# A change to a kernel

A Trainium2 kernel in raw Bass. Each change is traced through the code before it is run; then its result is given, and at the end why.

## The inputs

From the reference program:

~~~python
kernel_name = 'mk_gnn_preln_d1_gnn_r8_646952'
_drawn_inputs = setup_inputs
def setup_inputs(seed: int=0):
    np.random.seed(seed)
    _w = jnp.asarray
    def _rec_inputs():
        import jax
        import jax.numpy as jnp
        _gk = jax.random.key(seed)
        x = -0.000202 + 1 * jax.random.normal(jax.random.fold_in(_gk, 1), (12500, 64), jnp.float32)
        src = jax.random.randint(jax.random.fold_in(_gk, 2), (200000,), 0, 12500, jnp.int32)
        dst = jax.random.randint(jax.random.fold_in(_gk, 3), (200000,), 0, 12500, jnp.int32)
        _o = jnp.argsort(dst, stable=True)
        src = src[_o]
        dst = dst[_o]
        edge_attr_64 = -8.16379e-05 + 0.999858 * jax.random.normal(jax.random.fold_in(_gk, 12), (200000, 64), jnp.float32)
        return (x, src, dst, edge_attr_64)
    x, src, dst, edge_attr_64 = _rec_inputs()
    def _L0_gnn_setup():
        import jax, jax.numpy as jnp
        import numpy as np
        N_NODES = 12500
        N_EDGES = 200000
        IN_SIZE = 64
        OUT_SIZE = 64
        N_HEADS = 2
        NEG_SLOPE = 0.2
        BN_EPS = 1e-05
        key = jax.random.key(seed)
        ks = jax.random.split(key, 8)
        atom = jax.random.normal(ks[0], (N_NODES, IN_SIZE), dtype=jnp.float32)
        bond = jax.random.normal(ks[1], (N_EDGES, IN_SIZE), dtype=jnp.float32)
        W = jax.random.normal(ks[2], (IN_SIZE, OUT_SIZE * N_HEADS), dtype=jnp.float32) * 0.1
        attn_l = jax.random.normal(ks[3], (N_HEADS, OUT_SIZE), dtype=jnp.float32) * 0.1
        attn_r = jax.random.normal(ks[4], (N_HEADS, OUT_SIZE), dtype=jnp.float32) * 0.1
        bn_gamma = jnp.ones((OUT_SIZE,), dtype=jnp.float32)
        bn_beta = jnp.zeros((OUT_SIZE,), dtype=jnp.float32)
        src = jax.random.randint(ks[5], (N_EDGES,), 0, N_NODES, dtype=jnp.int32)
        dst = jax.random.randint(ks[6], (N_EDGES,), 0, N_NODES, dtype=jnp.int32)
        return {'atom': atom, 'bond': bond, 'W': W, 'attn_l': attn_l, 'attn_r': attn_r, 'bn_gamma': bn_gamma, 'bn_beta': bn_beta, 'src': src, 'dst': dst}
    _L0_gnn_all = _L0_gnn_setup()
    _L0_gnn_in = {k: v for k, v in _L0_gnn_all.items() if k in ('W', 'attn_l', 'attn_r', 'bn_gamma', 'bn_beta')}
    del _L0_gnn_all
    return {'x': x, 'src': src, 'dst': dst, 'edge_attr_64': edge_attr_64, 'L0_gnn_W': _L0_gnn_in['W'], 'L0_gnn_attn_l': _L0_gnn_in['attn_l'], 'L0_gnn_attn_r': _L0_gnn_in['attn_r'], 'L0_gnn_bn_gamma': _L0_gnn_in['bn_gamma'], 'L0_gnn_bn_beta': _L0_gnn_in['bn_beta']}
def setup_inputs(seed=0):
    import zlib
    import numpy as np
    out = dict(_drawn_inputs(seed))
    spreads = {'L0_gnn_bn_gamma': (1.0, 0.2), 'L0_gnn_bn_beta': (0.0, 0.1)}
    factors = {}
    for name, (base, spread) in spreads.items():
        noise = np.random.default_rng([zlib.crc32(name.encode()), seed]).standard_normal(out[name].shape)
        drawn = base * np.exp(spread * noise) if base else spread * noise
        out[name] = jnp.asarray(drawn.astype(out[name].dtype))
    for name, factor in factors.items():
        out[name] = (out[name] * factor).astype(out[name].dtype)
    return out
~~~

## The kernel

This version passes the check below. Parts that the changes do not touch are left out, as marked.

~~~python
import concourse.bass as bass
from concourse import mybir
from contextlib import ExitStack
N, E, F, H = 12500, 200000, 64, 2
P = 128
EPP = 2
GROUP = P * EPP
WIN = 32
CG = 16
CT = CG * EPP
NQ = 4
GQ, TQ = CG // NQ, CT // NQ
# ... lines 13 to 18 left out
NGP = NCH * CG
# ... lines 20 to 30 left out
NACC = N + WIN
NP_, NB = 125, 100
assert NP_ * NB == N
PS = (0, 112, 125)
EW_ROWS = 12512
F1 = F + 1
BIG = 1.0e37
NEG_SLOPE, LN_EPS, BN_EPS = 0.2, 1e-5, 1e-5
BP = 96
GT = 125
SROW = H + H * (F + 1)
assert E % GT == 0 and N % GT == 0
NR = 2
ZBL = NP_ * NR
NZ = N // ZBL
assert NZ * ZBL == N
LAG = 2
BN6 = 6
PRE = NZ - 6
NH = N // EPP
# ... lines 51 to 76 left out
    return [(EPP - 1, CG - 1)] if (m + 1) * ROW_SHARE // ROW_SPAN > m * ROW_SHARE // ROW_SPAN else []
ROW_CHUNKS = [c for c in range(NCH) if row_tiles(c)]
def rows_of_tile(c, j, g):
    return min(P, E - (c * CG + g) * GROUP - j * P)
def rows_due(n):
    return sum(rows_of_tile(c, *row_tiles(c)[0]) for c in ROW_CHUNKS[n % ROW_BUFS:n + 1:ROW_BUFS])
ZIN = NZ - 1
def z_upto(c):
    return max(0, min(c - LAG + 1 + 2 * (c == NCH - 1), ZIN))
def gnn_kernel(nc, x, src, dst, ea, w_l, gb_l, src_l, src_q, src_c, dst_l, dst_pad, dst_n, dst_r, base_l, base_q, base_o, ea_t, out):
    f32, i32, u8 = mybir.dt.float32, mybir.dt.int32, mybir.dt.uint8
    ALU, ACT, AX = mybir.AluOpType, mybir.ActivationFunctionType, mybir.AxisListType
    def view(ap, dims, off=0):
        return bass.AP(ap.tensor, ap.offset + off, [list(ap.ap[0])] + [list(d) for d in dims])
    with ExitStack() as ctx:
        def sb(name, shape, dt=f32):
            return ctx.enter_context(nc.sbuf_tensor(name, shape, dt))
        def sem(name):
            return ctx.enter_context(nc.semaphore(name))
        h_tab = nc.dram_tensor("h_tab", (N, FH), f32, kind="Internal").ap()
        er_tab = nc.dram_tensor("er_tab", ((EW_ROWS + WIN) * H,), f32, kind="Internal").ap()
# ... lines 98 to 103 stand in the diff
        work = sb("work", [P, XR + NZ * NR * F])
        assert XR <= NZ * NR * F and (NCH - 1) % 2 == 0 and EPP * NH == N
        gat = [view(work[:, :], [[CG * FH, EPP], [FH, CG], [1, FH]], i * XR) for i in range(2)]
        edge = [view(work[:, :], [[CG * F1, EPP], [F1, CG], [1, F1]], i * XR + GS) for i in range(2)]
        bt = [view(work[:, :], [[GROUP, CG // 2], [1, GROUP]], i * XR + GS + ES) for i in range(2)]
        xres = view(work[:, :], [[NR * F, NZ], [1, NR * F]], XR)
        zT = view(accf, [[NP_, NZ], [1, NP_]])
        Z_IN = NZ - 5
        HALF = F // H
        CP = P - HALF
        hT_cols = view(acc[CP:P, 0, :], [[NACC, H], [1, N]])
        onehot = sb("onehot", [P, CT, WIN])
        scaled = sb("scaled", [P, CT, H, WIN])
        ohT_i = sb("ohT_i", [P, NB4, GROUP], i32)
        ohT = ohT_i[:, :, :].bitcast(f32)
        srcI = sb("srcI", [P, NCH, EPP, CG], i32)
        rel_i = sb("rel_i", [P, NCH, EPP, CG], i32)
        rel = rel_i[:, :, :, :].bitcast(f32)
        er_run = sb("er_run", [P, NOG, WIN, H])
        er_idx = sb("er_idx", [P, NOG], i32)
        er_all = sb("er_all", [P, NOG * OWC])
# ... lines 125 to 134 left out
        ones = sb("ones", [P, P])
        iota_i = sb("iota_i", [P, WIN], i32)
# ... lines 137 to 145 left out
        wz = sb("wz", [F1, H, F1])
# ... lines 147 to 149 left out
        sdif = sb("sdif", [R2, GROUP])
        pT = sb("pT", [R2, GROUP])
# ... lines 152 to 159 left out
        bases = lanes[BP:BP + 1, 0:NGP].bitcast(i32)
# ... lines 161 to 164 left out
        head_in = sb("head_in", [1, H, CG + 1])
        carry = sb("carry", [R2, 2, R2])
        cin, cout = (carry[0:1, i, :].rearrange("p (h g) -> p h g", h=H) for i in range(2))
        cc = sb("cc", [R2, 2, R2])
        fmax = sb("fmax", [1, H, 1])
        fdif = sb("fdif", [1, H])
        fexp = sb("fexp", [1, H])
# ... lines 172 to 200 left out
        zrow = lend((EW_ROWS + WIN - N) * H)[0:1]
# ... lines 202 to 230 left out
        g_e, g_prod, g_s, g_diag, g_sb = piece(F1), piece(F), piece(H), piece(H, GT), piece(H, GT)
        g_mx, g_dif, g_ex, g_u = piece(H), piece(2 * H), piece(2 * H), piece(H, F1)
        g_old, g_new, g_init = piece(SROW), piece(SROW), piece(SROW)
        pt = [ctx.enter_context(nc.psum_tensor(f"pt{i}", [P, 512], f32)) for i in range(2)]
        p_s = ctx.enter_context(nc.psum_tensor("p_s", [P, 512], f32))
        p_m = ctx.enter_context(nc.psum_tensor("p_m", [P, 512], f32))
# ... lines 237 to 241 left out
        fb_ps = p_m[0:F1, 64:64 + H]
        tgt = p_m[:, 128:128 + NCH * NB4]
        iota = p_m[:, 512 - WIN:512]
# ... lines 245 to 320 left out
        open_diff = sem("open_diff")
        open_exp = sem("open_exp")
        open_all = sem("open_all")
        diff_ok = sem("diff_ok")
        p_ok = sem("p_ok")
        p_turned = sem("p_turned")
        scaled_ok = sem("scaled_ok")
# ... lines 328 to 347 left out
        q_ea = sem("q_ea")
        q_h = sem("q_h")
        q_er = sem("q_er")
        q_old = sem("q_old")
        q_diag = sem("q_diag")
        q_scores = sem("q_scores")
        q_diff = sem("q_diff")
        q_exp = sem("q_exp")
        q_terms = sem("q_terms")
        q_sum = sem("q_sum")
        q_new = sem("q_new")
        q_stored = sem("q_stored")
        q_free = sem("q_free")
        q_state_in = sem("q_state_in")
        q_state_turned = sem("q_state_turned")
        q_state_ok = sem("q_state_ok")
        q_done = sem("q_done")
        r_steps = sem("r_steps")
        r_made = sem("r_made")
        r_ok = sem("r_ok")
        r_turned = sem("r_turned")
# ... lines 369 to 376 stand in the diff
            if c < NCH - 1:
                return [(0, 8), (8, CG)]
            return [(g, min(g + 4, groups_in(c))) for g in range(0, groups_in(c), 4)]
        def sum_home(c, g):
            if c < NCH - 1:
                return po[g // 8], (g % 8) * H * WIN
            return (po[0], po[1], pt[1], p_s)[g // 4], (g % 4) * H * WIN
        SUMS = 2 * (NCH - 1) + len(sums_of(NCH - 1))
        def tiles_of(c, k):
            return [(j, g) for g in range(k * GQ, (k + 1) * GQ) for j in range(EPP)
                    if (c * CG + g) * GROUP + j * P < E
                    and (j, g) not in row_tiles(c) + col_tiles(c)]
        def far_regs(c, o0, o1):
            return nc.values_load_multi_w_load_instructions(
                offs[c:c + 1, o0:o1], engines=[mybir.EngineType.SP], min_val=0, max_val=(N - 1) * FH * 4,
                skip_runtime_bounds_check_because="src and dst hold numbers of nodes")[1]
        col_batches = [(c, j, r0) for c in range(NCH) for j, g in col_tiles(c) for r0 in range(0, P, COL_BATCH)]
        assert len(col_batches) <= COL_ROUND * (NCH - COL_FIRST)
        def col_regs(c, o0, o1, which):
            return nc.values_load_multi_w_load_instructions(
                coffs[c:c + 1, o0:o1], engines=[which], min_val=0, max_val=N - 1,
                skip_runtime_bounds_check_because="src and dst hold numbers of nodes")[1]
        h_bytes = h_tab.rearrange("n f -> (n f)").bitcast(u8)
        def gathers_upto(c, k):
            return sum(len(tiles_of(i, k)) for i in range(c % 2, c + 1, 2))
        def if_flag(eng, which):
            eng.wait_ge(flag_ok, 1)
            r = nc.values_load(flag, engines=[which], min_val=0, max_val=1)
# ... lines 405 to 408 left out
        def z_turned(b):
            return z_bank(b)[:, NR * H * F1:NR * H * F1 + NP_]
# ... lines 411 to 425 left out
        def _(sp):
            sp.dma_start(srcI[:, 0:RAW], src_l[:, 0:RAW]).then_inc(src0_in, 16)
            sp.dma_start(srcI[:, RAW:NCH], src_l[:, RAW:NCH]).then_inc(src_in, 16)
            sp.dma_start(drw_i[0:RP], bass.AP(dst_pad.tensor, 1, [[GROUP, RP], [RP * GROUP, RG], [1, GW]])).then_inc(drw_in, 16)
# ... lines 430 to 442 left out
            sp.dma_start(bases[:, :], base_l.rearrange("(p e) -> p e", p=1)).then_inc(bases_in, 16)
            sp.dma_start(base_b, bass.AP(base_l.tensor, 0, [[0, P], [1, NGP]])).then_inc(base_in, 16)
            for a in range(CG // NB4):
                sp.dma_start(base_4[a * WIN:(a + 1) * WIN].rearrange("p c b -> p (c b)"),
                             bass.AP(base_q.tensor, a * NCH * NB4, [[0, WIN], [1, NCH * NB4]])).then_inc(base_in, 16)
# ... lines 448 to 459 left out
            for p0, p1 in zip(PS, PS[1:]):
                sp.dma_start(er_tab[0:N * H].rearrange("(p b) -> p b", b=NB * H)[p0:p1],
                             er[p0:p1].rearrange("p b h -> p (b h)")).then_inc(ertab_in, 16)
            sp.dma_start(er_tab[N * H:(EW_ROWS + WIN) * H].rearrange("(p e) -> p e", p=1), zrow[:, :]).then_inc(ertab_in, 16)
# ... lines 464 to 468 left out
            def load_rows(c, part):
                b0 = sum(BATCHES) * (c - ROW_FIRST + 1) + part * BATCHES[0]
                for n, r0 in batches[b0:b0 + BATCHES[part]]:
                    if n >= ROW_BUFS:
                        sp.wait_ge(e_ok, NQ * (ROW_CHUNKS[n - ROW_BUFS] + 1))
                    for p, r in enumerate(far_regs(ROW_CHUNKS[n], r0, r0 + BATCH), r0):
                        sp.dma_start(row_tile[p:p + 1, n % ROW_BUFS, :].bitcast(u8),
                                     h_bytes[bass.ds(r, FH * 4)].rearrange("(o f) -> o f", o=1)
# ... lines 477 to 486 left out
            for c in range(1, NCH):
# ... lines 488 to 493 left out
                if c >= ROW_FIRST - 1:
                    sp.wait_ge(p_turned, c)
                    load_rows(c, 1)
            sp.wait_ge(zT_ok, Z_IN)
            sp.dma_start(zT[F:P, 0:Z_IN, :], view(acc[0:F, 1, :], [[NP_, Z_IN], [1, NP_]])).then_inc(z_packed, 16)
# ... lines 499 to 503 left out
            with if_flag(sp, ENG.SP):
                sp.wait_ge(q_init, 1)
                sp.dma_start(state_tab.rearrange("(p b) c -> p b c", p=GT), view(g_init, [[0, N // GT], [1, SROW]])
                             ).then_inc(q_cleared, 16)
                with sp.Fori(0, E // GT) as i:
                    sp.wait_ge(q_free, i + 1)
                    for t, sm, a in ((g_src, q_src, src), (g_dst, q_dst, dst)):
                        sp.dma_start(t, a[bass.ds(i * GT, GT)].rearrange("(p o) -> p o", o=1)).then_inc(sm, 16)
                    row = dst[bass.ds(i * GT, GT)]
                    sp.dma_start(g_row_i, row.rearrange("(o e) -> o e", o=1).broadcast_to([GT, GT])).then_inc(q_row, 16)
                    sp.dma_start(g_ea, ea[bass.ds(i * GT, GT), :]).then_inc(q_ea, 16)
                sp.wait_ge(q_free, E // GT + 1)
                with sp.Fori(0, N // GT) as b:
                    sp.wait_ge(q_state_turned, b + 1)
                    sp.dma_start(g_old, state_tab[bass.ds(b * GT, GT), :]).then_inc(q_state_in, 16)
# ... lines 519 to 524 left out
        def _(pool):
            nc.gpsimd.iota(part_i[:, :], [[1, 1]], base=0, channel_multiplier=1).then_inc(const_ok, 1)
            nc.gpsimd.memset(ident[:, :], 0.0).then_inc(const_ok, 1)
            nc.gpsimd.iota(iota_i[:, :], [[1, WIN]], base=0, channel_multiplier=0).then_inc(const_ok, 1)
            pool.wait_ge(const_ok, 3)
            nc.gpsimd.affine_select(out=ident[:, :], in_=ident[:, :], compare_op=ALU.not_equal, fill=1.0, base=0,
                                    pattern=[[-1, P]], channel_multiplier=1).then_inc(ident_ok, 1)
            nc.gpsimd.iota(due_all[:, 0:NCH - LAG - 1], [[ZBL, NCH - LAG - 1]], base=ZBL, channel_multiplier=0
                           ).then_inc(const_ok, 1)
            c = NCH - 1
            nc.gpsimd.iota(due_all[:, c - LAG:c - LAG + 1], [[0, 1]], base=ZBL * z_upto(c), channel_multiplier=0
                           ).then_inc(const_ok, 1)
            def keep_step(c, at):
                if c >= LEAD:
                    keep_step_late(c, at)
                elif c == RAW + 2:
                    if at == 7:
                        pool.wait_ge(sums_made, 2 * (c - 2))
                    elif at == 16:
                        pool.wait_ge(p_turned, c - 1)
                    elif at == 27:
                        pool.wait_ge(p_turned, c)
                elif c == RAW + 1:
                    if at == 4:
                        pool.wait_ge(scores_made, c - 2)
                    elif at == 11:
                        pool.wait_ge(p_turned, c - 2)
                    elif at == 19:
                        pool.wait_ge(sums_made, 2 * (c - 2))
                    elif at == 27:
                        pool.wait_ge(p_turned, c - 1)
                elif c == RAW:
                    if at == 15:
                        pool.wait_ge(own_turned, 1)
                    elif at == 22:
                        pool.wait_ge(er_added, 1)
                    elif at == 28:
                        pool.wait_ge(e_ok, NQ * RAW)
                elif c == RAW - 1 and 3 <= at <= 24 and at % 3 == 0:
                    pool.wait_ge(hT_ok, len(HT) - (25 - at) // 2)
            def keep_step_late(c, at):
                last = c == NCH - 1
                if at == 1:
                    pool.wait_ge(sums_made, 2 * (c - 1))
                elif at == (13 if last else 17):
                    pool.wait_ge(p_turned, c - (c == LEAD or last))
                elif last and at == 22:
                    pool.wait_ge(sums_made, 2 * c)
            def gather(c, k):
# ... lines 574 to 576 left out
                for n, (j, g) in enumerate(tiles_of(c, k), EPP * GQ * k):
                    keep_step(c, n)
                    row = gat[q][:, j, g, 0:F] if c < RAW else gat[q][:, j, g, :]
                    pool.indirect_dma_start(out=row, out_offset=None, in_=x if c < RAW else h_tab,
                                            in_offset=bass.IndirectOffsetOnAxis(ap=srcI[:, c, j, g:g + 1], axis=0)
# ... lines 582 to 590 left out
            for q in range(NOG):
                n = min(P, NGP - q * P)
                pool.indirect_dma_start(out=er_run[0:n, q].rearrange("p n h -> p (n h)"), out_offset=None, in_=er_runs,
                                        in_offset=bass.IndirectOffsetOnAxis(ap=er_idx[0:n, q:q + 1], axis=0)
# ... lines 595 to 601 left out
            with if_flag(pool, ENG.Pool):
# ... lines 603 to 605 left out
                at = bass.IndirectOffsetOnAxis
                pool.wait_ge(q_init, 1)
                nc.gpsimd.affine_select(out=g_below, in_=ones[0:GT, 0:GT], compare_op=ALU.is_gt, fill=0.0, base=0,
                                        pattern=[[-1, GT]], channel_multiplier=1).then_inc(q_free, 1)
                pool.wait_ge(q_cleared, 16)
                with pool.Fori(0, E // GT) as i:
                    wait_for(q_src, 16)
                    pool.indirect_dma_start(out=g_h, out_offset=None, in_=h_tab,
                                            in_offset=at(ap=g_src, axis=0)).then_inc(q_h, 16)
                    wait_for(q_dst, 16)
                    pool.indirect_dma_start(out=g_er, out_offset=None, in_=er_tab.rearrange("(n h) -> n h", h=H),
                                            in_offset=at(ap=g_dst, axis=0)).then_inc(q_er, 16)
                    pool.indirect_dma_start(out=g_old, out_offset=None, in_=state_tab,
                                            in_offset=at(ap=g_dst, axis=0)).then_inc(q_old, 16)
                    wait_for(q_new, 1)
                    pool.indirect_dma_start(out=state_tab, out_offset=at(ap=g_to, axis=0), in_=g_new, in_offset=None,
                                            bounds_check=N - 1, oob_is_err=False).then_inc(q_stored, 16)
# ... lines 623 to 625 left out
        def _(act):
# ... lines 627 to 678 left out
            for a, b in CLEAR[0:3]:
                nc.scalar.activation(accf[0:F1, a:b], view(zero1[0:F1, :], [[0, b - a]]), ACT.Copy).then_inc(acc_zeroed, 1)
# ... lines 681 to 685 left out
            for a, b in CLEAR[3:]:
                nc.scalar.activation(accf[0:F1, a:b], view(zero1[0:F1, :], [[0, b - a]]), ACT.Copy).then_inc(acc_zeroed, 1)
            def z_keep(b, turned, kept):
                act.wait_ge(turned, b + 1)
                nc.scalar.activation(zT[:, b, :], z_turned(b), ACT.Copy).then_inc(kept, 1)
            def z_keep_halves(b):
                act.wait_ge(zT_made, b + 1)
                for r in range(NR):
                    kept = nc.scalar.activation(acc[0:F, r, b * NP_:(b + 1) * NP_], z_turned(b)[r * F:(r + 1) * F], ACT.Copy)
                kept.then_inc(zT_ok, 1)
            def load_cols(c):
                b0 = COL_ROUND * (c - COL_FIRST + 2)
                for cc, j, r0 in col_batches[b0:b0 + COL_BATCHES[0]]:
                    n = cols_upto(cc - 1) + j
                    if n >= COL_BUFS:
                        act.wait_ge(cols_read, n - COL_BUFS + 1)
                    for i, r in enumerate(col_regs(cc, j * P + r0, j * P + r0 + COL_BATCH, ENG.Activation), r0):
                        copied = nc.scalar.activation(view(cols[0:HALF, n % COL_BUFS, 0, i:i + 1], [[P, H]]),
                                                      view(acc[CP:P, 0, bass.ds(r, 1)], [[NACC, H]]), ACT.Copy)
                    copied.then_inc(cols_ok, 1)
            def chunk(c):
                if c == NCH - 1:
# ... lines 708 to 721 stand in the diff
                if COL_FIRST - 2 <= c < NCH - 2:
                    load_cols(c)
            def root_table():
                act.wait_ge(open_all, NCH)
                nc.scalar.activation(fexp[:, 0:1], ones[0:1, 0:1], ACT.Sqrt).then_inc(root_warm, 1)
            def closing():
                chunk(NCH - 1)
                for b in range(NZ - 3, NZ):
                    if b == NZ - 1:
                        root_table()
                        act.wait_ge(last_read, 1)
                    z_keep(b, zT_made, zT_ok)
            act.wait_ge(coffs_ok, 1)
            act.wait_ge(cols_table_in, 32)
            for c in range(NCH - 1):
                chunk(c)
            with if_flag(act, ENG.Activation):
                closing()
                with act.Fori(0, E // GT) as i:
                    act.wait_ge(q_diff, i + 1)
                    nc.scalar.activation(g_ex, g_dif, ACT.Exp).then_inc(q_exp, 1)
# ... lines 743 to 759 left out
        def _(pe):
            mm = nc.tensor.matmul
            def z_block(b, made, kept):
# ... lines 763 to 765 left out
                for r in range(NR):
                    for hd in range(H):
                        c0 = (r * H + hd) * F1
                        m = mm(z_bank(b)[0:NP_, c0:c0 + F1], view(acc[0:F1, hd, 0:1], [[NR, NP_]], b * ZBL + r),
                               wz[:, hd, :], start=True, stop=True)
                m.then_inc(made, 1)
            def z_turn(b, read, turned):
                pe.wait_ge(read, b + 1)
                nc.tensor.transpose(z_turned(b), zn[0:NP_, b % 2].rearrange("p r f -> p (r f)"), ident[0:NP_, 0:NP_]
                                    ).then_inc(turned, 1)
# ... lines 776 to 788 left out
            def er_of(n):
                pe.wait_ge(hT_ok, n + 1)
                for i in range(*HT[n]):
                    m = mm(p_s[0:NP_, i * EPP * 2 * H:(i + 1) * EPP * 2 * H], hT(n)[:, i - HT[n][0], :], wlr2[:, :],
# ... lines 793 to 796 left out
            for i in range(H):
                m = mm(wb_ps[:, i * F:(i + 1) * F], wB[:, i, :], ident[0:F, 0:F], start=True, stop=True)
            m.then_inc(wl_turned, 1)
            er_table()
            def turn(c, k):
# ... lines 802 to 809 left out
                for j in range(EPP):
                    for i in range(2):
                        at = (j * 2 + i) * P
                        m = nc.tensor.transpose(pt[n % 2][:, at:at + P], bt[c % 2][:, 2 * k + i, j * P:(j + 1) * P], ident[:, :])
                        if (j, GQ * k + 2 * i) in col_tiles(c):
                            for h in range(H):
                                m = mm(pt[n % 2][:, at + h * HALF:at + (h + 1) * HALF],
# ... lines 817 to 819 left out
            def bond_scores(c):
                if c:
                    pe.wait_ge(scores_ok, c)
                for i in range(CG // 2):
                    m = mm(sT_ps, wpair[:, i, :, :].rearrange("p h g -> p (h g)"), bt[c % 2][:, i, :],
                           start=(i == 0), stop=False, skip_group_check=True)
                m.then_inc(bond_scored, 1)
            def col_scores(c):
                for j, g in col_tiles(c):
                    for i in range(H):
                        m = mm(sT_ps[:, j * P:(j + 1) * P], col_w[0:HALF, i, :, :].rearrange("p h g -> p (h g)"),
# ... lines 831 to 833 left out
            def own_turn():
                pe.wait_ge(own_in, 16 * NOG)
                for q in range(NOG):
                    n, cs = min(P, NGP - q * P), min(OC, NCH - q * OC)
                    for a in range(CG // NB4):
                        for hd in range(H):
                            c0 = q * OWC + hd * OC * NB4
                            m = mm(po[0][a * WIN:(a + 1) * WIN, c0:c0 + cs * NB4], er_run[0:n, q, :, hd],
                                   view(ident[0:n, :], [[CG, cs], [1, NB4]], a * NB4), start=True, stop=True)
                m.then_inc(own_turned, 1)
            def near_scores(c):
                pe.wait_ge(near_ok, c + 1)
                for b in range(NB4):
                    m = mm(sT_ps, er_st[:, b, :, :].rearrange("p h g -> p (h g)"), ohT[:, b, :], start=False, stop=False,
                           skip_group_check=True)
                m.then_inc(er_added, 1)
            def far_scores(c):
                pe.wait_ge(elh_ok, NQ * (c + 1))
                for j in range(EPP):
                    m = mm(sT_ps[:, j * P:(j + 1) * P], elh[:, c % 2, j, :, :].rearrange("p h g -> p (h g)"), ident[:, :],
# ... lines 854 to 863 left out
            mm(odd_ps, ones[0:RP, :], odd_n[0:RP, 0:1], start=True, stop=True).then_inc(odd_sum, 1)
            turn(1, 0)
            turn(1, 1)
            own_turn()
            near_scores(0)
            turn(1, 2)
            turn(1, 3)
            def chunk(c):
                new_z = range(z_upto(c - 1), z_upto(c)) if c >= LAG else range(0)
                if c == NCH - 1:
                    pe.wait_ge(sums_added, 2 * c)
                    z_block(NZ - 4, z_made, zT_ok)
                    z_turn(NZ - 5, z_ok, zT_made)
                far_scores(c)
                for b in z_seen(c) if c < NCH - 1 else [NZ - 4]:
                    z_turn(b, z_ok, zT_made)
                if c == NCH - 1:
                    pe.wait_ge(e_ok, NQ * c + NQ - 1)
                    z_block(NZ - 3, z_made, zT_ok)
                    z_block(NZ - 2, z_made, zT_ok)
                if RAW <= c + 1 < NCH:
# ... lines 885 to 896 stand in the diff
                    for b in new_z:
                        pe.wait_ge(sums_added, 2 * c)
                        z_block(b, z_made, zT_ok)
                if c == NCH - 1:
                    z_turn(NZ - 3, z_ok, zT_made)
                    pe.wait_ge(zT_ok, NZ - 3)
                pe.wait_ge(e_ok, NQ * (c + 1))
                for i, (g0, g1) in enumerate(sums_of(c)):
                    if g0 == 0 or c == NCH - 1:
                        pe.wait_ge(scaled_ok, c + 1 + i)
                    if c and g0 % 8 == 0:
                        pe.wait_ge(sums_added, 2 * (c - 1) + g0 // 8 + 1)
                    for g in range(g0, g1):
                        bank, w0 = sum_home(c, g)
                        for j in range(EPP):
                            m = mm(bank[0:F1, w0:w0 + H * WIN], edge[c % 2][:, j, g, :],
                                   scaled[:, j * CG + g, :, :].rearrange("p h w -> p (h w)"),
                                   start=(j == 0), stop=(j == EPP - 1))
                    m.then_inc(sums_made, 1)
                if c + 1 < NCH:
                    if c + 1 < RAW:
# ... lines 918 to 935 left out
            with if_flag(pe, ENG.PE):
                closing()
                with pe.Fori(0, E // GT) as i:
                    pe.wait_ge(q_diag, i + 1)
                    mm(p_s[0:GT, 0:H * GT], ones[0:GT, 0:GT], g_diag.rearrange("p h e -> p (h e)"),
                       start=True, stop=True).then_inc(q_scores, 1)
                    pe.wait_ge(q_terms, i + 1)
                    mm(p_m[0:GT, 0:H * F1], g_same, g_u.rearrange("p h f -> p (h f)"),
                       start=True, stop=True).then_inc(q_sum, 1)
                pe.sem_inc(q_state_turned, 1)
                with pe.Fori(0, N // GT) as b:
                    pe.wait_ge(q_state_in, b * 16 + 16)
                    pe.wait_ge(q_state_ok, b + 1)
                    for hd in range(H):
                        m = mm(p_r[0:F1, hd * GT:(hd + 1) * GT], g_old[:, H + hd * F1:H + (hd + 1) * F1],
# ... lines 951 to 959 left out
            mm(p_s[:, 0:2], fold[:, 0, :], col[:, BOTH], start=True, stop=True)
            mm(p_s[:, 2:3], fold[:, 1, :], col[:, 0:1], start=True, stop=True).then_inc(bn_sum, 1)
# ... lines 962 to 970 left out
        def _(dve):
            v = nc.vector
            done = [v_steps, 0]
            def step(ins):
                done[1] += 1
                ins.then_inc(done[0], 1)
                dve.wait_ge(done[0], done[1])
# ... lines 978 to 980 left out
            def signal(s):
                dve.sem_inc(s, 1)
            step(v.memset(ones[:, :], 1.0))
# ... lines 984 to 992 left out
            for r in range(CG // NB4):
                step(v.memset(view(own[r * WIN:(r + 1) * WIN, 0, :], [[CG + 1, NB4]], r * NB4), 1.0))
# ... lines 995 to 998 left out
            step(v.memset(head_in[:, :, CG:CG + 1], -BIG))
            for q in range(2):
                step(v.memset(edge[q][:, :, :, F:F1], 1.0))
            def rows_of(c, k):
                q, g0, g1 = c % 2, GQ * k, GQ * (k + 1)
                if k < NQ - 1 or not row_tiles(c):
                    return [(gat[q][:, :, g0:g1, :], slice(0, EPP), g0, g1)]
                n = ROW_CHUNKS.index(c) % ROW_BUFS
                if c == NCH - 1:
                    g = row_tiles(c)[0][1]
                    return [(gat[q][:, :, g0:g, :], slice(0, EPP), g0, g),
                            (row_tile[:, n:n + 1, :].unsqueeze(2), slice(0, 1), g, g + 1)]
                return [(gat[q][:, 0:1, g0:g1, :], slice(0, 1), g0, g1),
                        (gat[q][:, 1:2, g0:g1 - 1, :], slice(1, 2), g0, g1 - 1),
                        (row_tile[:, n:n + 1, :].unsqueeze(2), slice(1, 2), g1 - 1, g1)]
            def make_e(c, k):
# ... lines 1015 to 1019 left out
                for rows_h, js, g0, g1 in rows_of(c, k):
                    copied = v.tensor_copy(elh[:, q, js, :, g0:g1], rows_h[:, :, :, F:FH].rearrange("p j g h -> p j h g"))
                copied.then_inc(elh_ok, 1)
                dve.wait_ge(bond_turned, NQ * c + k + 1)
                turned = pt[k % 2][:, :].rearrange("p (j g f) -> p j g f", j=EPP, g=GQ)
                for rows_h, js, g0, g1 in rows_of(c, k):
                    added = v.tensor_tensor(edge[q][:, js, g0:g1, 0:F], rows_h[:, :, :, 0:F],
                                            turned[:, js, g0 - GQ * k:g1 - GQ * k, :], ALU.add)
# ... lines 1028 to 1035 left out
            def centred(c):
# ... lines 1037 to 1041 left out
                step(v.tensor_tensor(h, h, view(far_m, per_row), ALU.subtract))
                signal(raw_centred)
            def normalised(c):
# ... lines 1045 to 1048 left out
                signal(raw_var)
# ... lines 1050 to 1058 left out
            def centre(i):
# ... lines 1060 to 1063 left out
                step(v.tensor_tensor(tln[0:NP_, b0:b1], xln[0:NP_, b0:b1],
                                     view(ln_m[0:NP_, b0:b1], [[1, b1 - b0], [0, F]]), ALU.subtract))
                signal(ln_centred)
            def variance(i):
# ... lines 1068 to 1071 left out
                signal(ln_var)
            def normed(i):
# ... lines 1074 to 1078 left out
                signal(h_ok)
# ... lines 1080 to 1092 left out
            signal(wr_ok)
# ... lines 1094 to 1103 left out
            for hd in range(H):
                step(v.tensor_copy(wz[0:F, hd, 0:F], Wd[0:F, hd * F:(hd + 1) * F]))
                step(v.memset(wz[F:F1, hd, F:F1], 1.0))
# ... lines 1107 to 1112 left out
            for a in range(CG // NB4):
                w = slice(a * WIN, (a + 1) * WIN)
                step(v.tensor_scalar(tgt[w], base_4[w].rearrange("p c b -> p (c b)"), part[w], float(-a * WIN),
# ... lines 1116 to 1119 left out
            step(v.tensor_tensor(wide[0:RP], drw_i[0:RP, :, GROUP - 1], drw_i[0:RP, :, 0], ALU.subtract))
            step(v.tensor_scalar(wide[0:RP], wide[0:RP], float(WIN), None, ALU.is_ge))
            step(v.tensor_reduce(odd_n[0:RP, 1:2], wide[0:RP], AX.X, ALU.add))
            step(v.tensor_tensor(odd_n[0:RP, 0:1], odd_n[0:RP, 0:1], odd_n[0:RP, 1:2], ALU.add))
            signal(odd_ok)
# ... lines 1125 to 1129 left out
            signal(er_ok)
# ... lines 1131 to 1134 left out
            step(v.tensor_tensor(rel, rel_i[:, :, :, :], view(base_b, [[CG, NCH], [0, EPP], [1, CG]]), ALU.subtract))
# ... lines 1136 to 1148 left out
                step(v.tensor_copy(view(ends[:, CONNF, :], [[(CONNB - CONNF) * R2, 2], [1, 1]]), view(pen[:, :], [[GROUP, 2], [1, 1]])))
            def make_onehot(c):
                step(v.tensor_tensor(onehot[:, :, :], view(iota, [[0, CT], [1, WIN]]),
                                     view(rel[:, c], [[1, CT], [0, WIN]]), ALU.is_equal))
            def make_near(c):
                dve.wait_ge(near_in, 16 * (c + 1))
                also(v.tensor_tensor(ohT, ohT_i[:, :, :], view(tgt[:, c * NB4:(c + 1) * NB4], [[1, NB4], [0, GROUP]]),
                                     ALU.is_equal))
                v.tensor_tensor(er_st[:, :, :, :], view(er_all[:, :], [[1, NB4], [OC * NB4, H], [0, CG]], c // OC * OWC + c % OC * NB4),
                                view(own[:, :, :], [[CG, NB4], [0, H], [1, CG]]), ALU.mult).then_inc(near_ok, 1)
            dve.wait_ge(offs_in, 16)
            step(v.tensor_scalar(offs[0:NCH, :], offs[0:NCH, :], float(FH * 4), None, ALU.mult))
            signal(offs_ok)
            dve.wait_ge(odd_sum, 1)
            step(v.tensor_scalar(flag_n[:, 0:1], odd_ps[BP:BP + 1], 0.0, None, ALU.is_gt))
            dve.wait_ge(bases_in, 16)
            dve.wait_ge(const_ok, 5)
            step(v.tensor_copy(due[:, 0, :], view(bases, [[CG, NCH - LAG]], LAG * CG)))
            step(v.tensor_copy(due[:, 1, :], due_i))
            step(v.tensor_tensor(due[:, 2, :], due[:, 0, :], due[:, 1, :], ALU.is_lt))
            step(v.tensor_reduce(flag_n[:, 1:2], due[:, 2, :], AX.X, ALU.max))
# ... lines 1170 to 1175 stand in the diff
            centred(1)
            normalised(1)
            dve.wait_ge(own_turned, 1)
            whole = NCH // OC
            step(v.tensor_copy(er_all[:, 0:whole * OWC], po[0][:, 0:whole * OWC]))
            step(v.tensor_copy(view(er_all[:, :], [[OC * NB4, H], [1, NCH % OC * NB4]], whole * OWC),
                               view(po[0][:, :], [[OC * NB4, H], [1, NCH % OC * NB4]], whole * OWC)))
            make_near(0)
            scored(1)
            for k in range(NQ):
                make_e(1, k)
            dve.wait_ge(ident_ok, 1)
            step(v.tensor_tensor(fold[:, 0, :].rearrange("p (r f) -> p r f", r=NR), view(ident[:, :], [[0, NR], [1, F]]),
                                 view(ident[:, :], [[0, NR], [1, F]], F), ALU.add))
            step(v.tensor_scalar(fold[:, 0, :], fold[:, 0, :], 1.0 / NR, None, ALU.mult))
            step(v.tensor_tensor(fold[:, 1, :], ident[:, :], fold[:, 0, :], ALU.subtract))
            node, t, u = (a[0:NCH, :] for a in (coffs, coffs_t, coffs_u))
            dve.wait_ge(coffs_in, 16)
            step(v.tensor_scalar(t, node, 1311.0, None, ALU.mult))
            step(v.tensor_scalar(t, t, 17, None, ALU.logical_shift_right))
            step(v.scalar_tensor_tensor(node, t, -float(NB), node, ALU.mult, ALU.add))
            step(v.tensor_scalar(u, node, 0.0, None, ALU.is_lt))
            step(v.tensor_tensor(t, t, u, ALU.subtract))
# ... lines 1199 to 1203 left out
            signal(coffs_ok)
            def z_block(b, made, read, turned):
                z = z_bank(b)[0:NP_, :]
                n, zb = zw[0:NP_], zn[0:NP_, b % 2]
                dve.wait_ge(made, b + 1)
                step(v.tensor_scalar(rden[0:NP_], view(z, [[H * F1, NR], [F1, H]], F), 1e-30, float(H), ALU.max, ALU.mult))
                step(v.reciprocal(rden[0:NP_], rden[0:NP_]))
                step(v.tensor_tensor(n, view(z, [[H * F1, NR], [F1, H], [1, F]]),
                                     view(rden[0:NP_, 0, :], [[H, NR], [1, H], [0, F]]), ALU.mult))
                if b >= 2:
                    dve.wait_ge(turned, b - 1)
                v.tensor_tensor(zb, n[:, :, 0, :], n[:, :, 1, :], ALU.add).then_inc(read, 1)
            def z_stat(b, kept):
                dve.wait_ge(kept, b + 1)
                at = b * BN6 + (3 if b >= PRE else 0)
                also(v.bn_stats(stats[:, at:at + BN6], zT[:, b, :]))
            def z_stat_halves(b):
                dve.wait_ge(zT_ok, b + 1)
                at = b * BN6 + (3 if b >= PRE else 0)
                for r in range(NR):
                    also(v.bn_stats(stats[r * F:(r + 1) * F, at:at + BN6], acc[0:F, r, b * NP_:(b + 1) * NP_]))
# ... lines 1225 to 1230 left out
            def load_cols(c, i):
# ... lines 1232 to 1234 left out
                for cc, j, r0 in col_batches[b0:b0 + 1]:
# ... lines 1236 to 1238 left out
                    for i, r in enumerate(col_regs(cc, j * P + r0, j * P + r0 + COL_BATCH, ENG.DVE), r0):
                        copied = v.tensor_copy(view(cols[0:HALF, n % COL_BUFS, 0, i:i + 1], [[P, H]]),
                                               view(acc[CP:P, 0, bass.ds(r, 1)], [[NACC, H]]))
                    copied.then_inc(cols_dve_ok, 1)
            def chunk(c):
                last = c == NCH - 1
                if last:
                    base = last_base
# ... lines 1247 to 1249 left out
                else:
# ... lines 1251 to 1255 left out
                    base = base_regs(c, 0, 4)
                dve.wait_ge(scores_made, c + 1)
                step(v.tensor_scalar(s_low[:, :], sT_ps, NEG_SLOPE, None, ALU.mult))
                v.tensor_tensor(sL, sT_ps, s_low[:, :], ALU.max).then_inc(scores_ok, 1)
                dve.wait_ge(scores_ok, c + 1)
                also(v.tensor_tensor_scan(fw, pen[:, 0:GROUP], sL, -BIG, ALU.add, ALU.max))
                step(v.tensor_tensor_scan(view(bw, [[-1, GROUP]], GROUP - 1), view(pen[:, :], [[-1, GROUP]], GROUP),
                                          view(sL, [[-1, GROUP]], GROUP - 1), -BIG, ALU.add, ALU.max))
                step(v.tensor_copy(view(ends[:, TAILC, :], [[(HEADC - TAILC) * R2, 2], [1, 1]]),
                                   view(scans[:, :], [[1, 2], [1, 1]], GROUP - 1)))
                step(v.transpose(rows[:, :, :].rearrange("p i r -> p (i r)"), ends[:, :, :].rearrange("p i r -> p (i r)")))
                def rw(i, hd):
                    return rows[0:1, i, hd * CG:(hd + 1) * CG]
                for hd in range(H):
                    also(v.tensor_tensor_scan(tail_in[:, hd, 1:CG + 1], rw(LINKF, hd), rw(TAILC, hd),
                                              tail_in[:, hd, 0:1], ALU.add, ALU.max))
                    (step if hd else also)(v.tensor_tensor_scan(view(head_in[:, hd, :], [[-1, CG]], CG - 1),
                                              view(rw(LINKB, hd), [[-1, CG]], CG - 1),
                                              view(rw(HEADC, hd), [[-1, CG]], CG - 1), -BIG, ALU.add, ALU.max))
                also(v.tensor_tensor(cin, tail_in[:, :, 0:CG],
# ... lines 1276 to 1289 stand in the diff
                    also(v.tensor_copy(tail_in[:, :, 0:1], tail_in[:, :, CG:CG + 1]))
                    base += base_regs(c, 4, 8)
                if RAW <= c + 1 < NCH:
                    make_e(c + 1, 0)
                if last:
                    z_stat(NZ - 5, zT_ok)
                dve.wait_ge(p_turned, c + 1)
                if c:
                    dve.wait_ge(sums_made, 2 * c)
                if last:
                    for g0, g1 in sums_of(c):
                        for j in range(EPP):
                            t0, n = j * CG + g0, g1 - g0
                            part_ok = v.tensor_tensor(scaled[:, t0:t0 + n, :, :], view(onehot[:, t0:t0 + n, :], [[WIN, n], [0, H], [1, WIN]]),
                                                      view(p_m[:, t0:t0 + 1], [[1, n], [CT, H], [0, WIN]]), ALU.mult)
                        part_ok.then_inc(scaled_ok, 1)
                    z_stat(NZ - 4, zT_ok)
                    z_stat(NZ - 3, zT_ok)
                else:
                    v.tensor_tensor(scaled[:, :, :, :], view(onehot[:, :, :], [[WIN, CT], [0, H], [1, WIN]]),
                                    view(p_m[:, 0:H * CT], [[1, CT], [CT, H], [0, WIN]]), ALU.mult).then_inc(scaled_ok, 1)
                    base += base_regs(c, 8, CG)
                if c + 1 < NCH:
                    make_near(c + 1)
                if c == NCH - 2:
                    dve.wait_ge(scaled_ok, c + 1)
                    make_onehot(c + 1)
                    z_block(NZ - 5, z_made, z_ok, zT_made)
                for b in z_seen(c) if not last else []:
                    z_stat_halves(b)
                if RAW <= c + 1 < NCH - 1:
                    make_e(c + 1, 1)
                if c + 1 < NCH:
                    penalties(c + 1)
# ... lines 1324 to 1337 stand in the diff
                        if i and g == g0:
                            added.wait_op(sums_added, 2 * c + i, "sem-ge")
                        else:
                            added.wait_op(done[0], done[1], "sem-ge")
                        if g + 1 < g1:
                            also(added)
                        else:
                            added.then_inc(sums_added, 1)
                    if i < COL_BATCHES[1] and COL_FIRST - 2 <= c < NCH - 2:
                        load_cols(c, i)
                    if g1 == 8 and RAW <= c + 1 < NCH:
                        make_e(c + 1, 2 if c + 1 < NCH - 1 else 1)
            def closing():
                last_base[:] = base_regs(NCH - 1, 0, CG)
                pre_stats()
                chunk(NCH - 2)
                chunk(NCH - 1)
                z_block(NZ - 2, z_made, z_ok, zT_made)
                z_block(NZ - 1, z_made, z_ok, zT_made)
                z_stat(NZ - 2, zT_ok)
                dve.wait_ge(zT_made, NZ)
# ... lines 1359 to 1364 left out
            with if_flag(dve, ENG.DVE):
# ... lines 1366 to 1370 left out
                run(v.memset(g_e[:, F:F1], 1.0))
                signal(q_init)
                with dve.Fori(0, E // GT) as i:
# ... lines 1374 to 1382 left out
                    run(v.scalar_tensor_tensor(g_to, g_dup, float(N), g_dstf, ALU.mult, ALU.add))
# ... lines 1384 to 1394 left out
                    signal(q_diag)
# ... lines 1396 to 1401 left out
                    run(v.tensor_tensor(g_dif[:, 0:H], g_s, g_mx, ALU.subtract))
                    run(v.tensor_tensor(g_dif[:, H:2 * H], g_old[:, 0:H], g_mx, ALU.subtract))
                    signal(q_diff)
# ... lines 1405 to 1407 left out
                    signal(q_terms)
                    run(v.tensor_copy(g_new[:, 0:H], g_mx))
                    dve.wait_ge(q_sum, i + 1)
                    for hd in range(H):
                        c0 = H + hd * F1
                        run(v.scalar_tensor_tensor(g_new[:, c0:c0 + F1], g_old[:, c0:c0 + F1], g_ex[:, H + hd:H + hd + 1],
                                                   p_m[0:GT, hd * F1:(hd + 1) * F1], ALU.mult, ALU.add))
                    signal(q_new)
                signal(q_state_ok)
                dve.wait_ge(zT_ok, NZ)
                dve.wait_ge(z_packed, 16)
                with dve.Fori(0, N // GT) as b:
                    dve.wait_ge(q_state_turned, b + 2)
                    run(v.tensor_copy(acc[0:F1, :, bass.ds(b * GT, GT)],
                                      p_r[0:F1, 0:H * GT].rearrange("p (h n) -> p h n", h=H)))
                    signal(q_state_ok)
                signal(q_done)
# ... lines 1425 to 1452 left out
def kernel(**inputs):
# ... lines 1454 to 1460 left out
    dst_p = _np.full(EPAD + 2, N, _np.int32)
# ... lines 1462 to 1476 left out
    lay["dst_n"] = _np.broadcast_to(dst_p[1:1 + EPAD].reshape(NCH, CG // NB4, 1, NB4 * GROUP),
                                    (NCH, CG // NB4, WIN, NB4 * GROUP)).reshape(NCH, P, NB4 * GROUP)
# ... lines 1479 to 1482 left out
    base_p = _np.full(NOG * P, N, _np.int32)
# ... lines 1484 to 1492 left out
    args.append(nc.dram_tensor("out_0", (N, F), _mybir.dt.float32, kind="ExternalOutput").ap())
# ... lines 1494 to 1496 left out
~~~

## The check

Each version is built for the chip and then run in the instruction-level simulator with its race detector on. The run must end, and the outputs must be finite and agree with the reference within bounds. A version can fail by a data race, a semaphore race, a deadlock, NaN or inf, wrong values, a read of memory that it has not written, or a refusal by the build. The simulator fills memory that was never written with NaN and refuses most reads of bytes that still belong to an earlier tile.

## Change 1, to the kernel above

~~~diff
--- before.py
+++ after.py
@@ -98,6 +98,7 @@
         hT_tab = nc.dram_tensor("hT_tab", (F, N), f32, kind="Internal").ap()
         state_tab = nc.dram_tensor("state_tab", (N, SROW), f32, kind="Internal").ap()
         acc = sb("acc", [P, H, NACC])
+        acc_bytes = acc[:, :, :].bitcast(u8)
         accf = acc[:, :, :].rearrange("p h n -> p (h n)")
         GS, ES, BS = CT * FH, CT * F1, CG // 2 * GROUP
         XR = GS + ES + BS
@@ -369,8 +370,8 @@
         r_kept = sem("r_kept")
         def base_regs(c, g0, g1, which=mybir.EngineType.DVE):
             return list(nc.values_load_multi_w_load_instructions(
-                bases[0:1, c * CG + g0:c * CG + g1], engines=[which], min_val=0, max_val=N,
-                skip_runtime_bounds_check_because="bases was clamped to [0, N] when it was made")[1])
+                bases[0:1, c * CG + g0:c * CG + g1], engines=[which], min_val=0, max_val=N * 4,
+                skip_runtime_bounds_check_because="bases was clamped to [0, N] and then turned to bytes when it was made")[1])
         def groups_in(c):
             return min(CG, NGR - c * CG)
         def sums_of(c):
@@ -708,14 +709,14 @@
                     z_keep(NZ - 5, zT_made, zT_ok)
                 if c == NCH - 1:
                     z_keep(NZ - 4, zT_made, zT_ok)
+                act.wait_ge(diff_ok, c + 1)
+                if c:
+                    act.wait_ge(p_turned, c)
+                nc.scalar.activation(pT[:, :], sdif[:, :], ACT.Exp).then_inc(p_ok, 1)
                 act.wait_ge(open_diff, c + 1)
                 if c:
                     act.wait_ge(open_all, c)
                 nc.scalar.activation(fexp[:, :], fdif[:, :], ACT.Exp).then_inc(open_exp, 1)
-                act.wait_ge(diff_ok, c + 1)
-                if c:
-                    act.wait_ge(p_turned, c)
-                nc.scalar.activation(pT[:, :], sdif[:, :], ACT.Exp).then_inc(p_ok, 1)
                 if c < NCH - 1:
                     for b in z_seen(c):
                         z_keep_halves(b)
@@ -885,12 +886,12 @@
                     turn(c + 1, 0)
                     turn(c + 1, 1)
                     bond_scores(c + 1)
-                pe.wait_ge(open_exp, c + 1)
-                mm(fb_ps, ones[0:1, 0:F1], fexp[:, :], start=True, stop=True).then_inc(open_all, 1)
                 pe.wait_ge(p_ok, c + 1)
                 for j in range(EPP):
                     m = nc.tensor.transpose(p_e[:, :, j, :], pT[:, j * P:(j + 1) * P], ident[0:R2, 0:R2])
                 m.then_inc(p_turned, 1)
+                pe.wait_ge(open_exp, c + 1)
+                mm(fb_ps, ones[0:1, 0:F1], fexp[:, :], start=True, stop=True).then_inc(open_all, 1)
                 if RAW <= c + 1 < NCH:
                     turn(c + 1, 2)
                 if c == NCH - 2:
@@ -1170,6 +1171,7 @@
             step(v.tensor_tensor(flag, flag_n[:, 0:1], flag_n[:, 1:2], ALU.max))
             step(v.tensor_scalar(flag_n[:, 0:1], flag, float(N), None, ALU.mult))
             step(v.tensor_scalar(bases, bases, flag_n[:, 0:1], float(N), ALU.max, ALU.min))
+            step(v.tensor_scalar(bases, bases, 4.0, None, ALU.mult))
             signal(flag_ok)
             signal(lent_free)
             penalties(0)
@@ -1276,14 +1278,13 @@
                                      rows[0:1, CONNF, :].rearrange("p (h g) -> p h g", h=H), ALU.add))
                 step(v.tensor_tensor(cout, head_in[:, :, 1:CG + 1],
                                      rows[0:1, CONNB, :].rearrange("p (h g) -> p h g", h=H), ALU.add))
-                step(v.tensor_tensor(fmax[:, :, :], cin[:, :, 0:1], head_in[:, :, 0:1], ALU.max))
-                step(v.tensor_tensor(fdif[:, :], cin[:, :, 0], fmax[:, :, 0], ALU.subtract))
-                signal(open_diff)
                 also(v.transpose(cc[:, :, :].rearrange("p i r -> p (i r)"), carry[:, :, :].rearrange("p i r -> p (i r)")))
                 step(v.tensor_tensor(mx_ps, fw, bw, ALU.max))
                 step(v.scalar_tensor_tensor(mx_ps, pen_first[:, :], cc[:, 0, 0:1], mx_ps, ALU.add, ALU.max))
                 step(v.scalar_tensor_tensor(mx[:, :], pen_last[:, :], cc[:, 1, 0:1], mx_ps, ALU.add, ALU.max))
                 v.tensor_tensor(sdif[:, :], sL, mx[:, :], ALU.subtract).then_inc(diff_ok, 1)
+                step(v.tensor_tensor(fmax[:, :, :], cin[:, :, 0:1], head_in[:, :, 0:1], ALU.max))
+                v.tensor_tensor(fdif[:, :], cin[:, :, 0], fmax[:, :, 0], ALU.subtract).then_inc(open_diff, 1)
                 if last:
                     z_block(NZ - 3, z_made, z_ok, zT_made)
                 else:
@@ -1324,14 +1325,14 @@
                 if c == 0:
                     dve.wait_ge(acc_zeroed, len(CLEAR))
                 dve.wait_ge(open_all, c + 1)
-                at = acc[0:F1, :, bass.ds(base[0], 1)]
+                at = acc_bytes[0:F1, :, bass.ds(base[0], 4)].bitcast(f32)
                 if c:
                     dve.wait_ge(sums_added, 2 * c)
                 also(v.tensor_tensor(at, at, fb_ps.unsqueeze(2), ALU.mult))
                 for i, (g0, g1) in enumerate(sums_of(c)):
                     dve.wait_ge(sums_made, 2 * c + i + 1)
                     for g in range(g0, g1):
-                        at = acc[0:F1, :, bass.ds(base[g], WIN)]
+                        at = acc_bytes[0:F1, :, bass.ds(base[g], WIN * 4)].bitcast(f32)
                         bank, w0 = sum_home(c, g)
                         added = v.tensor_tensor(at, at, bank[0:F1, w0:w0 + H * WIN].rearrange("p (h w) -> p h w", h=H),
                                                 ALU.add)
~~~

### Trace

1. The hunks, in order.
- Hunk 1 adds `acc_bytes`, a u8 view of `acc`.
- Hunk 2 raises the limit in `base_regs` from `N` to `N * 4`.
- Hunk 3 (ACT): the exponential into `pT` now precedes the one into `fexp`. Semaphores: `diff_ok`, `p_turned`, `p_ok`, `open_diff`, `open_all`, `open_exp`.
- Hunk 4 (PE): the transposes into `p_e` now precede the matmul into `fb_ps`. Semaphores: `p_ok`, `p_turned`, `open_exp`, `open_all`.
- Hunk 5 (DVE): `bases` is multiplied by 4 before `flag_ok`.
- Hunk 6 (DVE): `fmax` and `fdif` move behind `sdif`, and `open_diff` rides on the `fdif` instruction.
- Hunk 7 (DVE): the two `acc` slices are taken in bytes and turned back to f32.

2. Hunks 1, 2, 5 and 7: are units and bounds consistent? `bases` is clamped to [0, 12500], so after the multiply it lies in [0, 50000], exact in the fp32 datapath. `max_val=N * 4` is 50000. A row of `acc` has NACC = 12532 words, or 50128 bytes. The largest window is 50000 + 32*4 = 50128, which fits exactly. The opening slice takes 4 bytes, one f32 per head. Every value is a multiple of 4, so the f32 operand is aligned. Within a head the byte run is contiguous, so the bitcast gives [F1, H, 32] or [F1, H, 1], the shapes that `bank` and `fb_ps.unsqueeze(2)` had before.

3. Does another reader of `bases` still want elements? `due[:, 0, :]` is copied from `bases` before the multiply, through a `step`. `flag_n` comes from `due`. The printed later uses go through `base_regs`: `last_base`, (c, 0, 4), (c, 4, 8) and (c, 8, CG), all used as offsets into `acc_bytes`. `base_b` and `base_4` are separate DMA copies from DRAM. The multiply is a `step`, so it has landed before those loads. Closed.

4. Hunk 6: is the data of `fmax` still valid? It reads `cin` and `head_in`. `also(cin)` and `step(cout)` precede it, and `head_in` was finished by an earlier `step`. Nothing between them writes either. `step(fmax)` completes before `fdif` reads it. `fdif` is not waited for on DVE, but its increment is attached to the instruction itself, so ACT sees finished bytes.

5. Can the next trip overwrite `fdif`, `fmax` or `cin` too early? In chunk c, DVE waits `open_all, c + 1` before the `acc` multiply. That needs the `fb_ps` matmul, which needs `open_exp`, which needs ACT to have read `fdif`, which needs `open_diff`. So all reads of trip c end before trip c+1 writes. The `tail_in` copy touches neither `fdif` nor `fmax`. Closed.

6. Hunk 3: waits by number.
- At c=0, ACT waits `diff_ok` 1, writes `pT`, then waits `open_diff` 1 and writes `fexp`.
- At c=1, it needs `p_turned` 1 for `pT` and `open_all` 1 for `fexp`; both are incremented by PE in its chunk 0.
- At the last trip the values are NCH-1, produced by trip NCH-2.

PE waits `p_ok` before `open_exp`, and ACT produces them in that order. DVE increments `diff_ok`, then `open_diff`, without waiting for either consumer in between. No cycle appears. `root_table` waits `open_all, NCH`, which PE reaches in its last chunk.

7. Hunk 4: which bank do the two PE outputs use? `fb_ps = p_m[0:F1, 64:64 + H]`. The definition of `p_e` is left out, but after `dve.wait_ge(p_turned, c + 1)` DVE reads the turned probabilities as `view(p_m[:, 0:H * CT], ...)`, columns 0 to 63. So the reader of the transposes is in `p_m`, one 2 KiB bank of 512 f32, and `fb_ps` is columns 64 and 65 of the same bank. `tgt` and `iota` also lie in `p_m`.

8. What ordered the bank before the change? PE issued the `fb_ps` matmul, then the transposes that increment `p_turned`. The Trainium skill's TensorE page states that matmuls start and complete in program order. `p_turned` c+1 therefore also meant that the `fb_ps` write was over, so DVE could read `p_m`.

9. What orders it now? PE at c=0: wait `p_ok` 1, two transposes, `p_turned` 1, wait `open_exp` 1, matmul into `p_m[0:65, 64:66]`, `open_all` 1. DVE at c=0: wait `p_turned` 1, then `v.tensor_tensor(scaled, ..., view(p_m[:, 0:H * CT], ...))` over 128 partitions. Its next tie to the matmul is `dve.wait_ge(open_all, c + 1)`, placed after `scaled`, after `make_near(c + 1)` and after `penalties`. `open_exp` does not depend on that `scaled` instruction. So the matmul and the read of `p_m` are unordered.

10. Are disjoint columns a defence? The bytes differ (0 to 63 against 64 to 65), but the Trainium skill's PSUM page says that collisions go by bank and 32-partition quadrant, with disjoint columns measured to collide as well. Both touch quadrants 0, 1 and 2. It raises `PSUM_COLLISION` and mostly gives the reader wrong data.

11. Can they really overlap in time? `scaled` covers CT*H*WIN = 32*2*32 = 2048 elements per partition, about 2 µs or more with a PSUM operand at one element a cycle. The `fexp` exponential follows the `pT` one directly on ACT and has only H elements, so `open_exp` arrives a few hundred ns after `p_ok`, close to when the transposes finish. In chunks without `make_e`, DVE does only the `tail_in` copy and register loads before its wait on `p_turned`. The matmul can land inside the read. In chunks with `make_e(c + 1, 0)`, DVE arrives later and the matmul may be over, but by timing alone.

12. Among the other users of the bank in that interval, `make_near(c + 1)` reads `tgt` in `p_m`, also before the `open_all` wait, with the same missing order. In the last chunk, `scaled` is four pieces of `p_m` reads, equally exposed. The final read of `fb_ps` itself waits `open_all` and is safe. A `start=True` matmul clears status bits, not data, so the probabilities survive the clear.

13. Weighing. The byte addressing, the moved `fdif` and the wait counts close. The one fault is that `p_turned` no longer covers the `fb_ps` write while DVE reads the same bank. It is met at the first chunk and repeats in every chunk. Doubt remains whether every schedule brings the accesses together. The forecast is a PSUM bank conflict between the PE write of `fb_ps` and the DVE read of `p_m` for `scaled`.

Verdict before the run: it fails with a data race (chance of passing: 27 in 100).

### Result

The version failed with a data race.

~~~text
PsumBankConflict: PSUM bank conflict (core 0): DVE READ(p_m) and the earlier PE WRITE(p_m) both use PSUM bank 3, partitions 0-31, and nothing orders them: the earlier instruction is PE instruction #208 and engine DVE is only synchronized with PE instructions through #207.
Prior Instruction I-6787 :  PE Matmult wait:S[open_exp]>=1 out=[dt.float32@p_m_set+64:[[512, 65], [1, 2]]] in=[dt.float32@fexp_set:[[2, 1], [1, 2]], dt.float32@ones_set:[[128, 1], [1, 65]]] start_tensor_calc=True stop_tensor_calc=True tile_size=(32, 128) tile_position=(0, 0)  update:S[open_all]++1
Current Instruction I-12038 : DVE TensorTensor wait:S[p_turned]>=1 out=[dt.float32@scaled_set:[[2048, 128], [1, 2048]]] in=[dt.float32@onehot_set:[[1024, 128], [32, 32], [0, 2], [1, 32]], dt.float32@p_m_set:[[512, 128], [1, 32], [32, 2], [0, 32]]] op=AluOpType.mult  update:S[scaled_ok]++1
~~~

## Trying a fix

Step 9 found this: PE #208, the `fb_ps` matmul, against `scaled` reading `p_m`, bank 3, with DVE synchronized only through #207. Waiting for `open_all` before `scaled` also covers step 12's `make_near` and last-chunk reads and keeps the new PE and ACT order.

~~~diff
--- before.py
+++ after.py
@@ -1296,4 +1296,5 @@
                     z_stat(NZ - 5, zT_ok)
                 dve.wait_ge(p_turned, c + 1)
+                dve.wait_ge(open_all, c + 1)
                 if c:
                     dve.wait_ge(sums_made, 2 * c)
~~~

`open_all` rides on the `fb_ps` matmul, so `scaled` and every later read of `p_m` in the chunk follow that write. No cycle arises: the matmul needs `open_exp`, which needs `open_diff`, issued on DVE before the new wait, and the earlier `open_all`. The count c + 1 is the later wait's own. The remaining risk is the byte-addressed register slices, which the first chunk had not yet reached; their arithmetic closes, so passing is likely. Chance of passing: 82 in 100.

The patched version passed the check.

The pass bears out the missing order; the patched version was not run on a chip. The patch cures the fault: `scaled`, and `make_near(c + 1)` behind it, now follow the `fb_ps` write. As before the change, `scaled` starts only when the opening exponential and matmul are done, so on DVE the freedom of the new order is taken back. The older `dve.wait_ge(open_all, c + 1)` before `at` is now redundant and could go. The run did not test the byte-addressing hunks alone.

## Why change 1 failed

The deciding rule, from the Trainium skill's PSUM page, is that two engines need an order per bank and quadrant, even for disjoint columns. Before the change, PE program order put the opening matmul ahead of the increment that DVE awaited, so that one wait covered both writes. A chip would be harmed where the accesses overlap: the page reports error 1004 and mostly wrong data for the reader. No run on a chip is shown.

The trace in hindsight. The forecast was right. Steps 7 to 9 decided it.

Step 11 is wrong for the last chunk, which has no `make_e(c + 1, 0)`: there DVE runs `z_block(NZ - 3, ...)` and `z_stat(NZ - 5, zT_ok)` before its wait on `p_turned`, and no `tail_in` copy. Step 3's "`flag_n` comes from `due`" is only half right: column 1 does, while column 0 first comes from `odd_ps`. Nothing in its conclusion rests on that. Step 11's overlap times are estimates and were not needed, since the checker asks only for an order. So step 13's doubt about schedules had no bearing on the result.

To carry over. When a PE instruction that writes PSUM is moved past an increment that another engine waits on, list every access of the other engines to the bank and quadrants that it writes, whatever the columns. Check that each is still ordered with it: either the access waits for an increment on the PE instruction or on a matmul, transpose or drain behind it, or the PE instruction waits until the access has finished.
